# A change to a kernel

A Trainium2 kernel in raw Bass. Each change is traced through the code before it is run; then its result is given, and at the end why.

## The inputs

From the reference program:

~~~python
kernel_name = 'mk_conv_seq_d2_conv_nchw192_r2_380ab9'
~~~

The reference program's inputs, by name, type and shape:

~~~text
x: float32 [8, 96, 32, 32]
L0_conv_W_in: float32 [96, 384]
L0_conv_conv_w: float32 [192, 1, 4]
L0_conv_conv_b: float32 [192]
L0_conv_W_x: float32 [192, 38]
L0_conv_W_dt: float32 [6, 192]
L0_conv_b_dt: float32 [192]
L0_conv_A_log: float32 [192, 16]
L0_conv_D: float32 [192]
L0_conv_W_out: float32 [192, 96]
L0_conv_ln_g: float32 [96]
L0_conv_ln_b: float32 [96]
L1_conv_ln_g: float32 [96]
L1_conv_ln_b: float32 [96]
L1_conv_W_in: float32 [96, 384]
L1_conv_conv_w: float32 [192, 4]
L1_conv_conv_b: float32 [192]
L1_conv_W_xproj: float32 [192, 38]
L1_conv_W_dt: float32 [6, 192]
L1_conv_b_dt: float32 [192]
L1_conv_A_log: float32 [192, 16]
L1_conv_D: float32 [192]
L1_conv_W_out: float32 [192, 96]
~~~

## The kernel

This version passes the check below. Parts that the changes do not touch are left out, as marked.

~~~python
import numpy as np
import concourse.bass as bass
from concourse import mybir
from contextlib import ExitStack
B, C, H, W = 8, 96, 32, 32
T = H * W
DI = 2 * C
NS = 16
RANK = C // 16
TAPS = 4
P = 128
DM = DI - P
PAIRS = B // 2
HALF = T // 2
BIG = 1.0e34
EPS = 1e-5
ROWS, FWD, BWD = "rows", "fwd", "bwd"
LAYER = {ROWS: 0, FWD: 1, BWD: 1}
TILES = 3
B_ROWS = 2 * NS
SPLIT_ROWS = B_ROWS + 2 * RANK
C_AT = 64
X_ROWS = C_AT + 2 * NS
# ... lines 24 to 35 stand in the diff
        _at += _n
for _name, _n in [("ident", P), ("mean", C), ("centre", C), ("sel", 2 * NS), ("split", 2), ("ln", 4)]:
    _cols[_name, None] = (_at, _n)
# ... lines 39 to 44 stand in the diff
PE_ORDER = ("ahead", "sum_0", "jobs", "sum_1")
ACT_ORDER = ("ahead_a", "jobs")
# ... lines 47 to 64 stand in the diff
            out.append((at["dbl"][j] + n, name, j))
    out.append((at["dbl"][1] + 4, "bc_in", 0))
    for u in range(6):
        out.append((at["dt"][u], "dt", u))
    for k in range(TILES):
        out.append((at["exp"][k], "dt_exp", k))
        out.append((at["ln"][k], "dt_ln", k))
        out.append((at["u"][k], "u", k))
    if kind != BWD:
        for u in range(6):
            out.append((at["z"][u], "z", u))
            out.append((at["z"][u] + 1, "gate", u))
    return [(s, name, kind, pair, i) for s, name, i in sorted(out, key=lambda x: x[0])]
def fills_post(kind, pair, at=None):
    t = at or POST[kind]
    out = [(t["gated"][k], "gated", k) for k in range(TILES)]
    out += [(t["w_out"][c], "w_out", c) for c in range(4)]
    if kind == ROWS:
        out += [(t["centre"][c], "centre", c) for c in range(4)]
        out += [(t["var"][c], "var", c) for c in range(8)]
        out += [(t["log"][i], "log", i) for i in range(4)]
        out += [(t["rstd"][i], "rstd", i) for i in range(4)]
# ... lines 87 to 112 stand in the diff
        for f in fills:
            for s, *job in f:
                slots[s].append(tuple(job))
        return {"kind": kind, "pair": pair, "slots": slots}
    def alone(*fills):
        jobs = sorted((x for f in fills for x in f), key=lambda x: x[0])
        return {"kind": None, "slots": [[tuple(x[1:]) for x in jobs]]}
# ... lines 120 to 126 stand in the diff
        elif name == "skip" or name in LATER and i in LATER[name]:
            later.append((LATER[name][i], name, kind, pair, i))
        else:
            now.append((s, name, kind, pair, i))
    later.sort(key=lambda x: x[0])
    second = fills_prep(ROWS, 1, SECOND_ROWS)
    image = z_jobs(fills_prep(FWD, 0, FIRST_IMAGE), False)
    first_z = z_jobs(fills_prep(FWD, 0, FIRST_IMAGE), True)
    parts = [
        alone(now),
        item(ROWS, 0, later, second),
        item(ROWS, 1, fills_post(ROWS, 0, FAST_POST), [x for x in image if x[0] < STEPS]),
        alone([x for x in image if x[0] >= STEPS]),
    ]
    for p in range(1, PAIRS):
# ... lines 142 to 148 left out
        parts.append(item(FWD, p - 1, *fills))
        parts.append(item(BWD, p - 1, fills_prep(ROWS, p + 1) if p + 1 < PAIRS else fills_prep(FWD, p)))
    parts.append(item(FWD, PAIRS - 1, fills_post(BWD, PAIRS - 2), fills_prep(BWD, PAIRS - 1)))
    parts.append(item(BWD, PAIRS - 1))
    parts.append(alone(fills_post(BWD, PAIRS - 1)))
    step = unit = use = 0
    for part in parts:
        part["step"] = step
        if part["kind"]:
# ... lines 158 to 165 stand in the diff
    return parts
def build_program(nc, x, wpack, out):
    f32, bf16 = mybir.dt.float32, mybir.dt.bfloat16
    ALU, ACT = mybir.AluOpType, mybir.ActivationFunctionType
    PARTS = plan()
    ITEMS = [p for p in PARTS if p["kind"]]
    ALL_STEPS = STEPS * len(ITEMS)
    with ExitStack() as ctx:
        sb = lambda name, shape, dt=f32: ctx.enter_context(nc.sbuf_tensor(name, shape, dt))
        ps = lambda name, shape: ctx.enter_context(nc.psum_tensor(name, shape, f32))
        sem = lambda name: ctx.enter_context(nc.semaphore(name))
        wp = sb("wp", [P, NKEPT])
        sel = sb("sel", [C, 2, NS], bf16)
# ... lines 179 to 187 stand in the diff
        u_ab = sb("u_ab", [P, 2, T])
# ... lines 189 to 195 stand in the diff
        w_centre = sb("w_centre", [C, C])
        b_centre = sb("b_centre", [C, 1])
        w_sum = sb("w_sum", [P, 3])
        ring = sb("ring", [P, RING, T])
        c_ring = sb("c_ring", [P, C_RING, T])
        a_ring = sb("a_ring", [P, A_RING, T])
        eps = sb("eps", [C, 1])
        neg_a = sb("neg_a", [P, 2, 2 * NS])
        b_ps = ps("b_ps", [P, 2, T])
        y_ps = ps("y_ps", [P, T])
        bank = ps("bank", [P, 2, HALF])
        c_rows = nc.dram_tensor("c_rows", (2, 2, NS, T), f32, kind="Internal").ap()
        def col(name, layer=None):
            at, n = _cols[name, layer]
# ... lines 210 to 214 left out
        delta_of = lambda kind, pair, k: delta_ab[:, k, :] if k < 2 else delta_m[:, parity(kind, pair), :]
        u_of = lambda kind, pair, k: u_ab[:, k, :] if k < 2 else u_m[:, parity(kind, pair), :]
        def y_name(kind, pair):
            if kind == ROWS:
                return FWD if pair == 0 else ROWS
            return ROWS if pair == PAIRS - 1 else FWD
        yv_of = lambda kind, pair, k: yv[y_name(kind, pair)][:, k, :]
# ... lines 222 to 240 stand in the diff
        affine_done, s_split, s_sums = sem("affine_done"), sem("w_dt_split"), sem("w_sums")
        unit_of = {j[:4]: j[4] for p in PARTS for slot in p["slots"] for j in slot}
        c_uses, spread = [], [0] * C_RING
        for g in range(ALL_STEPS):
# ... lines 245 to 257 stand in the diff
            return x1 if kind != ROWS or pair == 1 else io
        BC_LOADS, DT_LOADS = 16 * 3, 16 * len(DT_TERMS)
        block = ctx.enter_context(nc.Block())
        def wait(eng, s, value):
            if value > 0:
                eng.wait_ge(s, value)
# ... lines 264 to 267 left out
        def walk(order, job, **phases):
            for n, part in enumerate(PARTS):
# ... lines 270 to 279 left out
                for s in range(STEPS):
                    for phase in order:
                        if phase == "jobs":
                            for j in part["slots"][s]:
                                job(*j)
                        elif phase in LEAD:
                            if s + LEAD[phase] < STEPS or PARTS[n + 1]["kind"]:
                                phases[phase](g0 + s + LEAD[phase])
                        else:
# ... lines 289 to 314 stand in the diff
                                     parts3[B_ROWS:SPLIT_ROWS, :, g, :]).then_inc(K["dt_loaded"][kind], 16)
                    for g in range(3):
                        sp.dma_start(both(b_in[B_ROWS * g:B_ROWS * (g + 1), slot, :]),
                                     parts3[0:B_ROWS, :, g, :]).then_inc(K["bc_loaded"][kind], 16)
                elif name == "w_out" and kind == BWD:
                    b, j = i // 2, i % 2
                    landed(sp, name, kind, pair, i)
                    sp.dma_start(half(out[2 * pair + b], j), half(io[:, b, :], j)).then_inc(out_stored, 16)
            def look_ahead_c(g):
# ... lines 324 to 326 left out
                rows = c_rows[parity(kind, pair)]
                if g % STEPS == 0:
                    sp.wait_ge(c_kept, 32 * (g // STEPS + 1))
                wait(sp, g_ready, g - C_RING + 1)
                c = c_ring[:, g % C_RING, :]
                if k < 2:
                    sp.dma_start(c, rows[k, n:n + 1, :].to_broadcast([P, T])).then_inc(c_spread[g % C_RING], 16)
                else:
                    for b in range(2):
                        sp.dma_start(c[b * DM:(b + 1) * DM, :],
                                     rows[b, n:n + 1, :].to_broadcast([DM, T])).then_inc(c_spread[g % C_RING], 16)
            walk(SP_ORDER, job, ahead_c=look_ahead_c)
# ... lines 339 to 345 stand in the diff
                return sel_m[:, n, :, :].rearrange("p b c -> p (b c)")
            def look_ahead(g):
                if g >= ALL_STEPS:
                    return
                kind, pair, k, n = step_at(g)
                if g % STEPS == 0:
                    pe.wait_ge(K["bc_loaded"][kind], BC_LOADS * (pair + 1))
                wait(pe, h_ready, g - 1)
                for j in range(2):
                    last = nc.tensor.matmul(half(b_ps[:, g % 2, :], j), pick(k, n), half(b_in[:, parity(kind, pair), :], j), start=True, stop=True)
                last.then_inc(b_ready, 1)
            def sum_half(g, j):
                n = g % NS
                pe.wait_ge(g_ready, g + 1)
                if n == 0:
                    wait(pe, y_taken, 2 * (g // NS - 1) + j + 1)
                nc.tensor.matmul(half(y_ps[:, :], j), ident, half(ring[:, g % RING, :], j),
                                 start=(n == 0), stop=(n == NS - 1)).then_inc(g_summed, 1)
            def sum_0(g):
                if g >= SUM_LAG:
                    sum_half(g - SUM_LAG, 0)
            def sum_1(g):
                if g >= SUM_LAG:
                    sum_half(g - SUM_LAG, 1)
                if g == ALL_STEPS - 1:
# ... lines 371 to 406 stand in the diff
                    pe.wait_ge(K["dt_loaded"][kind], DT_LOADS * (pair + 1))
                    product(unit, P, [(w_dt[:, layer, k, :], half(dt_in[:, :], j))])
                elif name == "w_out":
                    pe.wait_ge(gated_done[kind], 3 * (pair + 1))
                    w = by_batch("w_out", layer)
                    product(unit, C, [(w[0], half(yv_of(kind, pair, k), j)), (w[1 + k], half(yv_of(kind, pair, 2), j))])
                elif name == "centre":
                    pe.wait_ge(norm_done, 4 * pair + k + 1)
                    product(unit, C, [(w_centre[:, :], half(x1[:, k, :], j))])
                elif name == "var":
                    c = i % 4
                    landed(pe, "w_out" if i < 4 else "centre", kind, pair, c)
                    product(unit, C, [(col("mean")[0:C, :], half(squares(c // 2), c % 2))])
# ... lines 420 to 426 stand in the diff
            def look_ahead(g):
                if g >= ALL_STEPS:
                    return
                kind, pair, k, n = step_at(g)
                if n == 0:
                    act.wait_ge(K["set_ready"][kind], 3 * pair + nth(k))
                wait(act, h_ready, g - A_RING + 1)
                nc.scalar.activation(a_ring[:, g % A_RING, :], delta_of(kind, pair, k), ACT.Exp,
                                     scale=neg_a[:, LAYER[kind], m_of(k) * NS + n:m_of(k) * NS + n + 1]).then_inc(a_ready, 1)
            loaded = [None]
            def table(name):
                if loaded[0] != name:
# ... lines 439 to 496 stand in the diff
                    table("natural_log_exp_and_others")
                    act.wait_ge(K["dt_exp"][kind], 3 * pair + nth(i))
                    nc.scalar.activation(d, d, ACT.Ln, bias=1.0).then_inc(K["dt_logged"][kind], 1)
                elif name == "w_out":
# ... lines 501 to 520 stand in the diff
                    act.wait_ge(logged, 4 * pair + i + 1)
                    nc.scalar.activation(squares(b), squares(b), ACT.Exp, scale=-0.5).then_inc(rstd_done, 1)
                elif name == "affine":
                    act.wait_ge(norm_done, 4 * pair + 2 + i + 1)
                    ln = col("ln")
                    nc.scalar.activation(x1[:, i, :], x1[:, i, :], ACT.Identity, scale=ln[0:C, 2:3],
                                         bias=ln[0:C, 3:4]).then_inc(affine_done, 1)
# ... lines 528 to 539 stand in the diff
                for b in range(2):
                    last = nc.vector.tensor_copy(sel_m[:, :, b, :],
                                                 sel[:, b, :].rearrange("p (n o) -> p n o", o=1).to_broadcast([C, NS, P // 2]))
                last.then_inc(s_sel, 1)
                for layer in range(2):
                    f = ring[0:DT_ROWS, layer, 0:3 * P]
                    hi = ring[0:DT_ROWS, 2 + layer, 0:3 * P // 2].bitcast(bf16)
                    part = w_dt[:, layer, :, :].rearrange("p k c -> p (k c)")
                    masks = col("split")[0:DT_ROWS, :]
                    nc.vector.tensor_copy(hi, f).then_inc(s_split, 1)
                    dve.wait_ge(s_split, 4 * layer + 1)
                    nc.vector.scalar_tensor_tensor(out=f, in0=hi, scalar=masks[:, 0:1], in1=f, op0=ALU.mult, op1=ALU.add).then_inc(s_split, 1)
                    dve.wait_ge(s_split, 4 * layer + 2)
                    nc.vector.tensor_copy(hi, f).then_inc(s_split, 1)
                    dve.wait_ge(s_split, 4 * layer + 3)
                    nc.vector.scalar_tensor_tensor(out=part, in0=hi, scalar=masks[:, 1:2], in1=f, op0=ALU.mult, op1=ALU.add).then_inc(s_split, 1)
                wo = col("w_out", 0).rearrange("p (v c) -> p v c", v=3)
                nc.vector.tensor_reduce(w_sum[:, :], wo, mybir.AxisListType.X, ALU.add).then_inc(s_sums, 1)
                dve.wait_ge(s_sums, 1)
                nc.vector.tensor_scalar(w_sum[:, :], w_sum[:, :], -1.0 / C, None, ALU.mult).then_inc(s_sums, 1)
                dve.wait_ge(s_sums, 2)
                for v in range(3):
                    last = nc.vector.tensor_scalar(wo[:, v, :], wo[:, v, :], w_sum[:, v:v + 1], None, ALU.add)
                last.then_inc(s_sums, 1)
                nc.vector.tensor_scalar(w_centre[:, :], col("centre")[0:C, :], col("ln")[0:C, 0:1], None, ALU.mult)
# ... lines 565 to 569 left out
                last = nc.vector.tensor_scalar(neg_a[:, :, :], neg_a[:, :, :], -1.0, None, ALU.mult)
                last.then_inc(s_const, 1)
            def look_ahead(g):
# ... lines 573 to 575 left out
                if n == 0:
                    dve.wait_ge(K["set_ready"][kind], 3 * pair + nth(k))
                dve.wait_ge(b_ready, g + 1)
                b = b_ps[:, g % 2, :]
                nc.vector.tensor_tensor(b, u_of(kind, pair, k), b, ALU.mult).then_inc(b_used, 1)
            def take(tile, j):
                it = ITEMS[tile // TILES]
                kind, pair, k = it["kind"], it["pair"], tile % TILES
                if j == 0:
                    dve.wait_ge(K["skip_done"][kind], 3 * pair + k + 1)
                    if kind == FWD:
                        dve.wait_ge(K["skip_done"][BWD], 3 * pair + k + 1)
                    if kind == BWD:
                        dve.wait_ge(y_taken, 2 * (tile - TILES + 1))
                dve.wait_ge(g_summed, 2 * NS * (tile + 1) - 1 + j)
                y = half(yv_of(kind, pair, k), j)
                nc.vector.tensor_tensor(y, y, half(y_ps[:, :], j), ALU.add).then_inc(y_taken, 1)
# ... lines 593 to 595 left out
            def scan(g):
# ... lines 597 to 599 left out
                wait(dve, g_summed, 2 * (g - RING + 1))
# ... lines 601 to 603 left out
                nc.vector.tensor_tensor_scan(out=h, data0=a, data1=b, initial=0.0,
                                             op0=ALU.mult, op1=ALU.add).then_inc(h_ready, 1)
            def take_last(g):
                if g == ALL_STEPS - 1:
                    for j in range(2):
                        take(g // NS, j)
            def job(name, kind, pair, i, unit, use):
# ... lines 611 to 659 stand in the diff
        def _(pool):
            def product(g):
                pool.wait_ge(h_ready, g + 1)
                pool.wait_ge(c_spread[g % C_RING], c_uses[g])
                r = ring[:, g % RING, :]
                nc.gpsimd.tensor_tensor(r, r, c_ring[:, g % C_RING, :], ALU.mult).then_inc(g_ready, 1)
            def job(name, kind, pair, i, unit, use):
                if name == "u":
                    d, u = delta_of(kind, pair, i), u_of(kind, pair, i)
                    pool.wait_ge(K["dt_logged"][kind], 3 * pair + nth(i))
                    nc.gpsimd.tensor_tensor(d, d, u, ALU.add).then_inc(K["dt_added"][kind], 1)
                    pool.wait_ge(K["dt_added"][kind], 3 * pair + nth(i))
                    if kind != ROWS:
                        nc.gpsimd.tensor_tensor(u, d, xs[:, i, :], ALU.mult).then_inc(K["set_ready"][kind], 1)
                        return
                    nc.gpsimd.tensor_tensor(u, d, xs[:, i, :], ALU.mult).then_inc(u_done, 1)
                    pool.wait_ge(u_done, 3 * pair + nth(i))
                    starts = d.rearrange("p (s t) -> p s t", t=W)[:, :, 0:1]
# ... lines 678 to 684 stand in the diff
                    b = i % 2
                    pool.wait_ge(rstd_done, 4 * pair + i + 1)
                    nc.gpsimd.tensor_tensor(x1[:, b, :], x1[:, b, :], squares(b), ALU.mult).then_inc(norm_done, 1)
            def tile_of(kind, pair):
                return TILES * ordinal[kind, pair]
            walk(("product", "jobs"), job, product=product)
def pack(inputs):
    wp = np.zeros((P, NCOL), np.float32)
    def put(name, layer, a, row=0, at=0):
        c = _cols[name, layer][0] + at
        wp[row:row + a.shape[0], c:c + a.shape[1]] = a
# ... lines 696 to 705 stand in the diff
                put("w_dbl", layer, w[:P], 0, b * X_ROWS + at)
                put("w_dbl", layer, w[P:], b * DM, 2 * X_ROWS + at)
            for q in range(len(DT_TERMS)):
                put("w_dt", layer, w_dt[:, :P], RANK * (2 * q + b), b * P)
                put("w_dt", layer, w_dt[:, P:], RANK * (2 * q + b), 2 * P + b * DM)
        put("w_out", layer, w_out[:P])
        put("w_out", layer, w_out[P:], 0, C)
        put("w_out", layer, w_out[P:], DM, 2 * C)
        rows = np.concatenate([g("conv_w").reshape(DI, TAPS), g("conv_b")[:, None], g("b_dt")[:, None], g("D")[:, None]], axis=1)
# ... lines 715 to 733 left out
def kernel(**inputs):
# ... lines 735 to 739 left out
    wpack = nc.dram_tensor("wpack", (P, NCOL), mybir.dt.float32, kind="ExternalInput").ap()
# ... lines 741 to 744 left out
~~~

## The check

Each version is built for the chip and then run in the instruction-level simulator with its race detector on. The run must end, and the outputs must be finite and agree with the reference within bounds. A version can fail by a data race, a semaphore race, a deadlock, NaN or inf, wrong values, a read of memory that it has not written, or a refusal by the build. The simulator fills memory that was never written with NaN and refuses most reads of bytes that still belong to an earlier tile.

## Change 1, to the kernel above

~~~diff
--- before.py
+++ after.py
@@ -24,12 +24,12 @@
 DT_TERMS = ((0, 0), (0, 1), (1, 0), (1, 1), (0, 2), (2, 0))
 DT_ROWS = 2 * RANK * len(DT_TERMS)
 STEPS = TILES * NS
-RING = 4
+RING = 5
 C_RING = 4
 C_LEAD = 3
 A_RING = 3
 _cols, _at = {}, 0
-for _name, _n in [("w_xr", 3 * P), ("w_z", 3 * P), ("w_dbl", 3 * X_ROWS), ("w_out", 3 * C),
+for _name, _n in [("w_z", 3 * P), ("w_dbl", 3 * X_ROWS), ("w_out", 3 * C),
                   ("small", 2 * 7), ("a_log", 2 * NS)]:
     for _layer in range(2):
         _cols[_name, _layer] = (_at, _n)
@@ -39,6 +39,11 @@
     _at += _n
 NKEPT = _at
 for _layer in range(2):
+    _cols["w_xr", _layer] = (_at, DI)
+    _at += DI
+    _cols["taps", _layer] = (_at, TAPS * DI)
+    _at += TAPS * DI
+for _layer in range(2):
     _cols["w_dt", _layer] = (_at, 3 * P)
     _at += 3 * P
 NCOL = _at
@@ -47,18 +52,15 @@
 SP_ORDER = ("ahead_c", "jobs")
 DVE_ORDER = ("take_0", "scan", "take_1", "ahead", "jobs", "last")
 LEAD = {"ahead": 1, "ahead_c": C_LEAD, "ahead_a": 2}
-SUM_LAG = 2
+SUM_LAG = 3
 def fills_prep(kind, pair, at=None):
     at = at or PREP
     out = []
     for u in range(6):
-        out.append((at["xr"][u], "xr", u))
+        out.append((at["xr"][u], "xr_first", u))
+        out.append((at["xr"][u] + 1, "xr", u))
+        out.append((at["xr"][u] + 2, "silu", u))
     for k in range(TILES):
-        for m in range(TAPS - 1):
-            out.append((at["conv"][k] + m, "conv", 3 * k + m))
-        for j in range(2):
-            out.append((at["tanh"][k] + j, "tanh", 2 * k + j))
-            out.append((at["tanh"][k] + 1 + j, "silu", 2 * k + j))
         out.append((at["skip"][k], "skip", k))
     for j in range(2):
         for n, name in enumerate(("dbl", "split_hi", "split_mid", "split_lo")):
@@ -87,26 +89,26 @@
         out += [(t["norm"][i], "norm", i) for i in range(4)]
         out += [(t["affine"][i], "affine", i) for i in range(2)]
     return [(s, name, kind, pair, i) for s, name, i in sorted(out, key=lambda x: x[0])]
-PREP = dict(xr=(0, 1, 2, 2, 5, 5), conv=(2, 4, 6), tanh=(5, 7, 9), skip=(12, 15, 15), dbl=(12, 15),
-            dt=(20, 21, 32, 32, 26, 24), exp=(24, 36, 29), ln=(28, 37, 31), u=(29, 40, 32),
-            z=(15, 17, 17, 19, 20, 21))
-POST = {ROWS: dict(gated=(2, 2, 7), w_out=(9, 9, 11, 14), var=(15, 15, 17, 18, 33, 34, 35, 35),
+PREP = dict(xr=(0, 2, 4, 6, 8, 10), skip=(14, 16, 16), dbl=(13, 16),
+            dt=(22, 23, 34, 34, 27, 26), exp=(26, 38, 31), ln=(30, 39, 33), u=(31, 42, 34),
+            z=(18, 20, 22, 24, 25, 28))
+POST = {ROWS: dict(gated=(2, 2, 7), w_out=(12, 13, 15, 17), var=(19, 20, 20, 21, 33, 34, 35, 35),
                    log=(30, 30, 38, 39), rstd=(31, 31, 42, 44), norm=(31, 31, 43, 44), centre=(33, 33, 33, 34),
                    affine=(44, 46)),
-        BWD: dict(gated=(0, 2, 4), w_out=(7, 7, 7, 9))}
+        BWD: dict(gated=(0, 2, 4), w_out=(11, 12, 13, 14))}
 LATER = {"skip": (0, 1, 2), "dt": {4: 1, 5: 2, 2: 6, 3: 7},
          "dt_exp": {2: 3, 1: 9}, "dt_ln": {2: 3, 1: 9}, "u": {2: 4, 1: 10}}
-LATER_Z = (11, 15, 17, 24, 35, 35)
-SECOND_ROWS = dict(xr=(12, 13, 14, 14, 15, 16), conv=(13, 15, 17), tanh=(15, 17, 19), skip=(26, 28, 30),
-                   dbl=(23, 24), dt=(31, 32, 38, 39, 32, 33), exp=(32, 40, 33), ln=(32, 42, 33),
-                   u=(32, 42, 34), z=(36, 38, 39, 40, 40, 43))
+LATER_Z = (8, 9, 10, 24, 30, 32)
+SECOND_ROWS = dict(xr=(12, 14, 16, 18, 20, 22), skip=(26, 28, 30),
+                   dbl=(25, 28), dt=(34, 35, 38, 39, 36, 37), exp=(36, 40, 38), ln=(37, 42, 39),
+                   u=(38, 43, 39), z=(36, 37, 39, 40, 41, 43))
 FAST_POST = dict(gated=(1, 2, 4), w_out=(6, 7, 9, 9), var=(7, 9, 9, 9, 17, 18, 20, 21), log=(9, 11, 20, 21),
                  rstd=(11, 13, 22, 22), norm=(11, 13, 22, 24), centre=(14, 14, 16, 16), affine=(23, 26))
-FIRST_IMAGE = dict(xr=(28, 28, 30, 30, 31, 32), conv=(28, 30, 33), tanh=(31, 33, 35), skip=(42, 43, 45),
-                   dbl=(38, 39), dt=(44, 45, 47, 49, 45, 46), exp=(46, 49, 48), ln=(48, 53, 48),
-                   u=(58, 60, 59), z=(4, 4, 5, 6, 7, 8))
+FIRST_IMAGE = dict(xr=(28, 29, 31, 32, 34, 35), skip=(42, 43, 45),
+                   dbl=(38, 41), dt=(47, 48, 50, 52, 48, 49), exp=(49, 52, 51), ln=(51, 56, 51),
+                   u=(61, 63, 62), z=(1, 3, 5, 7, 9, 11))
 CONSTANTS = 18.5
-BANKED = {"constants", "xr", "z", "dbl", "dt", "w_out", "centre", "var"}
+BANKED = {"constants", "xr_first", "z", "dbl", "dt", "w_out", "centre", "var"}
 def plan():
     def item(kind, pair, *fills):
         slots = [[] for _ in range(STEPS)]
@@ -120,7 +122,7 @@
     load = lambda pair, slot: [(slot, "load", ROWS, pair, 0)]
     z_jobs = lambda fills, them: [x for x in fills if (x[1] in ("z", "gate")) == them]
     now, later = load(0, -2) + load(1, -1) + [(CONSTANTS, "constants", ROWS, 0, 0)], []
-    first = dict(PREP, xr=(0, 1, 2, 3, 4, 5), conv=(2, 4, 6), tanh=(5, 7, 9), dbl=(12, 13), z=LATER_Z)
+    first = dict(PREP, xr=(0, 1, 2, 3, 4, 5), dbl=(12, 13), z=LATER_Z)
     for s, name, kind, pair, i in fills_prep(ROWS, 0, first):
         if name in ("z", "gate"):
             later.append((s, name, kind, pair, i))
@@ -158,8 +160,8 @@
             step += STEPS
         for slot in part["slots"]:
             for n, (name, kind, pair, i) in enumerate(slot):
-                takes = name in BANKED and not (name == "xr" and kind == BWD)
-                tanh = name in ("tanh", "z")
+                takes = name in BANKED
+                tanh = name in ("xr", "z")
                 slot[n] = (name, kind, pair, i, unit if takes else None, use if tanh else None)
                 unit += takes
                 use += tanh
@@ -179,9 +181,9 @@
         sel_m = sb("sel_m", [C, NS, 2, P // 2], bf16)
         io = sb("io", [C, 2, T])
         x1 = sb("x1", [C, 2, T])
-        xr = sb("xr", [P, TILES, T])
+        scratch = sb("scratch", [C, 2, T])
+        w_conv = sb("w_conv", [C, 2, TAPS, DI])
         xs = sb("xs", [P, TILES, T])
-        th = sb("th", [P, 2, HALF])
         yv = {k: sb(f"yv_{k}", [P, TILES, T]) for k in (ROWS, FWD)}
         sz = {k: sb(f"sz_{k}", [P, TILES, T]) for k in (ROWS, FWD)}
         delta_ab = sb("delta_ab", [P, 2, T])
@@ -189,7 +191,7 @@
         delta_m = sb("delta_m", [P, 2, T])
         u_m = sb("u_m", [P, 2, T])
         b_in = sb("b_in", [C, 2, T], bf16)
-        dbl = sb("dbl", [X_ROWS, 2, HALF])
+        c_out = sb("c_out", [X_ROWS, 2, HALF])
         parts3 = sb("parts3", [SPLIT_ROWS, 2, 3, HALF], bf16)
         dt_in = sb("dt_in", [DT_ROWS, T], bf16)
         w_dt = sb("w_dt_parts", [DT_ROWS, 2, 3, P], bf16)
@@ -222,19 +224,20 @@
         sz_of = lambda kind, pair, k: sz[y_name(kind, pair)][:, k, :]
         half = lambda ap, j: ap[:, j * HALF:(j + 1) * HALF]
         m_of = lambda k: 0 if k < 2 else 1
-        squares = lambda b: xr[0:C, b, :]
+        squares = lambda b: scratch[:, b, :]
         s_sel, s_w, s_const, s_nega = sem("sel_made"), sem("weights_in"), sem("constants_ready"), sem("a_made")
-        s_halved = sem("small_halved")
+        s_halved, s_taps, taps_in = sem("small_halved"), sem("taps_folded"), sem("taps_in")
         b_ready, b_used = sem("b_ready"), sem("b_used")
         c_spread, c_kept = [sem(f"c_spread_{i}") for i in range(C_RING)], sem("c_kept")
         a_ready, h_ready = sem("a_ready"), sem("h_ready")
         g_ready, g_summed, y_taken = sem("g_ready"), sem("g_summed"), sem("y_taken")
-        produced, evacuated = sem("bank_produced"), sem("bank_evacuated")
+        produced = [sem(f"bank_produced_{i}") for i in range(2)]
+        evacuated = [sem(f"bank_evacuated_{i}") for i in range(2)]
         K = {n: {k: sem(f"{n}_{k}") for k in LAYER} for n in (
-            "conv_done", "skip_done", "hi_done", "mid_ready", "lo_done", "bc_loaded", "dt_loaded",
+            "skip_done", "hi_done", "mid_ready", "c_cut", "hi_ready", "bc_loaded", "dt_loaded",
             "dt_exp", "dt_logged", "dt_added", "set_ready")}
-        xr_ready, u_done = sem("xr_ready_bwd"), sem("u_done_rows")
-        th_ready, th_used = sem("tanh_ready"), sem("tanh_used")
+        u_done = sem("u_done_rows")
+        th_ready = sem("tanh_ready")
         gated_done = {k: sem(f"gated_done_{k}") for k in (ROWS, BWD)}
         x_loaded = [sem(f"x_loaded_{i}") for i in range(2)]
         out_stored, logged, rstd_done, norm_done = sem("out_stored"), sem("logged"), sem("rstd_done"), sem("norm_done")
@@ -245,13 +248,17 @@
             spread[g % C_RING] += 2 if g % STEPS // NS == 2 else 1
             c_uses.append(16 * spread[g % C_RING])
         use_of = {j[:4]: j[5] for p in PARTS for slot in p["slots"] for j in slot}
-        made = {"silu": "tanh", "gate": "z"}
-        order = [use_of[made[j[0]], *j[1:4]] for p in PARTS for slot in p["slots"] for j in slot if j[0] in made]
-        assert order == sorted(order)
-        def halved(eng, name, kind, pair, i):
-            eng.wait_ge(th_used, use_of[made[name], kind, pair, i] + 1)
-        def landed(eng, name, kind, pair, i):
-            eng.wait_ge(evacuated, unit_of[name, kind, pair, i] + 1)
+        made = {"silu": "xr", "gate": "z"}
+        takes = lambda name: "xr_first" if name in ("xr", "silu") else "z" if name == "gate" else name
+        def unit_for(name, kind, pair, i):
+            return unit_of[takes(name), kind, pair, i]
+        def landed(eng, name, kind, pair, *which):
+            last = {}
+            for i in which:
+                u = unit_for(name, kind, pair, i)
+                last[u % 2] = max(last.get(u % 2, 0), u // 2 + 1)
+            for b in sorted(last):
+                eng.wait_ge(evacuated[b], last[b])
         ready_order = {k: sorted(range(TILES), key=lambda t: (PREP["u"][t], t)) for k in LAYER}
         nth = lambda k: ready_order[ROWS].index(k) + 1
         def source(kind, pair):
@@ -289,26 +296,32 @@
                             phases[phase](g0 + s)
         @block.sync
         def _(sp):
+            taps = lambda layer: wpack[0:C, _cols["taps", layer][0]:_cols["taps", layer][0] + TAPS * DI]
             sp.dma_start(wp[:, :], wpack[:, 0:NKEPT]).then_inc(s_w, 16)
+            sp.dma_start(w_conv[:, 0, :, :], taps(0).rearrange("p (m c) -> p m c", m=TAPS)).then_inc(s_w, 16)
+            for layer in range(2):
+                at = _cols["w_xr", layer][0]
+                sp.dma_start(a_ring[0:C, 0, layer * DI:(layer + 1) * DI], wpack[0:C, at:at + DI]).then_inc(s_w, 16)
+            sp.dma_start(w_conv[:, 1, :, :], taps(1).rearrange("p (m c) -> p m c", m=TAPS)).then_inc(taps_in, 16)
             sp.dma_start(ring[0:DT_ROWS, 0:2, 0:3 * P],
-                         wpack[0:DT_ROWS, NKEPT:].rearrange("p (l c) -> p l c", l=2)).then_inc(s_w, 16)
+                         wpack[0:DT_ROWS, _cols["w_dt", 0][0]:].rearrange("p (l c) -> p l c", l=2)).then_inc(s_w, 16)
             def job(name, kind, pair, i, unit, use):
                 if name == "load":
                     dst = source(kind, pair)
                     if pair > 1:
                         if pair > 2:
-                            landed(sp, "z", ROWS, pair - 1, 5)
+                            landed(sp, "z", ROWS, pair - 1, 4, 5)
                         wait(sp, out_stored, 64 * (pair - 2))
                     for b in range(2):
                         sp.dma_start(dst[:, b, :], x[2 * pair + b]).then_inc(x_loaded[pair % 2], 16)
                 elif name == "bc_in":
                     slot = parity(kind, pair)
-                    landed(sp, "dbl", kind, pair, 1)
+                    sp.wait_ge(K["c_cut"][kind], 2 * (pair + 1))
                     wait(sp, g_ready, STEPS * (ordinal[kind, pair] - 1))
                     for h in range(2):
                         sp.dma_start(half(c_rows[slot].rearrange("b n t -> (b n) t"), h),
-                                     dbl[C_AT:X_ROWS, h, :]).then_inc(c_kept, 16)
-                    sp.wait_ge(K["lo_done"][kind], 2 * (pair + 1))
+                                     c_out[C_AT:X_ROWS, h, :]).then_inc(c_kept, 16)
+                    landed(sp, "dbl", kind, pair, 0, 1)
                     both = lambda dst: dst.rearrange("p (j t) -> p j t", j=2)
                     for q, (g, _) in enumerate(DT_TERMS):
                         sp.dma_start(both(dt_in[2 * RANK * q:2 * RANK * (q + 1), :]),
@@ -339,7 +352,7 @@
             sp.wait_ge(out_stored, 64 * PAIRS)
         @block.tensor
         def _(pe):
-            pe.wait_ge(s_w, 32)
+            pe.wait_ge(s_w, 80)
             def pick(k, n):
                 if k < 2:
                     return sel[:, k, n:n + 1].to_broadcast([C, P])
@@ -371,36 +384,68 @@
                     for left in range(g - SUM_LAG + 1, g + 1):
                         for j in range(2):
                             sum_half(left, j)
+            def room(unit):
+                wait(pe, evacuated[unit % 2], unit // 2)
             def product(unit, rows, terms):
-                wait(pe, evacuated, unit - 1)
+                room(unit)
                 for n, (w, m) in enumerate(terms):
                     last = nc.tensor.matmul(bank[0:rows, unit % 2, :], w, m, start=(n == 0), stop=(n == len(terms) - 1))
-                last.then_inc(produced, 1)
+                last.then_inc(produced[unit % 2], 1)
+            def convolve(unit, kind, pair, k, j, shifts):
+                layer, src = LAYER[kind], source(kind, pair)
+                if k < 2:
+                    parts = [(0, P, k * 0, k)]
+                else:
+                    parts = [(b * DM, DM, P, b) for b in range(2)]
+                for d in shifts:
+                    for row, rows, at, b in parts:
+                        w = w_conv[:, layer, TAPS - 1 - d, at:at + rows]
+                        o = bank[row:row + rows, unit % 2, :]
+                        x_b = src[:, b, :]
+                        if kind == ROWS:
+                            o = o.rearrange("p (s t) -> p s t", t=W)[:, :, d:W]
+                            m = half(x_b, j).rearrange("p (s t) -> p s t", t=W)[:, :, 0:W - d]
+                        elif kind == FWD:
+                            lo = d if j == 0 else 0
+                            o, m = o[:, lo:HALF], x_b[:, j * HALF + lo - d:(j + 1) * HALF - d]
+                        else:
+                            hi = HALF - d if j == 1 else HALF
+                            o, m = o[:, 0:hi], x_b[:, j * HALF + d:j * HALF + hi + d]
+                        last = nc.tensor.matmul(o, w, m, start=(d == 0), stop=(d == TAPS - 1))
+                return last
             def by_batch(name, layer, rows=P):
                 w = col(name, layer).rearrange("p (v c) -> p v c", v=3)
                 return [w[0:rows, v, :] for v in range(3)]
             def job(name, kind, pair, i, unit, use):
                 layer = LAYER[kind]
                 k, j = i // 2, i % 2
-                if name in ("xr", "z") and unit is not None:
-                    src = source(kind, pair)
-                    if name == "xr" and i == 0:
+                if name == "xr_first":
+                    if i == 0:
                         if kind == ROWS:
                             pe.wait_ge(x_loaded[pair % 2], 32 * (pair // 2 + 1))
                         else:
                             pe.wait_ge(affine_done, 2 * (pair + 1))
-                    w = by_batch("w_xr" if name == "xr" else "w_z", layer, C)
+                        if kind != BWD and pair == 0:
+                            pe.wait_ge(s_taps, layer + 1)
+                    room(unit)
+                    convolve(unit, kind, pair, k, j, (0, 1))
+                elif name == "xr":
+                    u = unit_for(name, kind, pair, i)
+                    convolve(u, kind, pair, k, j, (2, 3)).then_inc(produced[u % 2], 1)
+                elif name == "z":
+                    src = source(kind, pair)
+                    w = by_batch("w_z", layer, C)
                     if k < 2:
                         product(unit, P, [(w[0], half(src[:, k, :], j))])
                     else:
                         product(unit, P, [(w[1 + b], half(src[:, b, :], j)) for b in range(2)])
                 elif name == "constants":
-                    wait(pe, evacuated, unit - 1)
+                    room(unit)
                     nc.tensor.matmul(bank[0:C, unit % 2, 0:1], col("centre")[0:C, :], col("ln")[0:C, 1:2],
-                                     start=True, stop=True).then_inc(produced, 1)
+                                     start=True, stop=True).then_inc(produced[unit % 2], 1)
                     pe.wait_ge(s_const, 1)
                 elif name == "dbl":
-                    halved(pe, "silu", kind, pair, 5)
+                    landed(pe, "silu", kind, pair, i, 2 + i, 4 + i)
                     w = by_batch("w_dbl", layer)
                     product(unit, X_ROWS, [(w[k], half(xs[:, k, :], i)) for k in range(TILES)])
                 elif name == "dt":
@@ -420,7 +465,7 @@
             walk(PE_ORDER, job, ahead=look_ahead, sum_0=sum_0, sum_1=sum_1)
         @block.scalar
         def _(act):
-            act.wait_ge(s_w, 32)
+            act.wait_ge(s_w, 80)
             for layer in range(2):
                 nc.scalar.activation(neg_a[:, layer, :], col("a_log", layer), ACT.Exp).then_inc(s_nega, 1)
             act.wait_ge(s_halved, 1)
@@ -439,58 +484,53 @@
                     nc.scalar.preload_act_table_set(name)
                     loaded[0] = name
             def full(unit):
-                act.wait_ge(produced, unit + 1)
+                act.wait_ge(produced[unit % 2], unit // 2 + 1)
                 return bank[:, unit % 2, :]
-            def tanh(src, use, **kw):
-                table("exp_and_others")
-                wait(act, th_used, use - 1)
-                return nc.scalar.activation(th[:, use % 2, :], src, ACT.Tanh, **kw).then_inc(th_ready, 1)
+            def empty(unit, last):
+                last.then_inc(evacuated[unit % 2], 1)
             def job(name, kind, pair, i, unit, use):
                 layer = LAYER[kind]
                 k, j = i // 2, i % 2
                 sm = small[layer]
                 if name == "xr":
-                    src = half(xr[:, k, :], j)
                     if ordinal[kind, pair] and j == 0:
                         before = ITEMS[ordinal[kind, pair] - 1]
                         act.wait_ge(K["set_ready"][before["kind"]], 3 * before["pair"] + nth(k))
-                    if unit is not None:
-                        src = full(unit)
-                        nc.scalar.activation(half(xr[:, k, :], j), src, ACT.Copy)
-                    nc.scalar.activation(half(xs[:, k, :], j), src, ACT.Identity, scale=sm[:, m_of(k), 3:4],
-                                         bias=sm[:, m_of(k), 4:5]).then_inc(xr_ready if unit is None else evacuated, 1)
-                elif name == "tanh":
-                    act.wait_ge(K["conv_done"][kind], 9 * pair + 3 * (k + 1))
-                    tanh(half(xs[:, k, :], j), use)
+                    src = full(unit_for(name, kind, pair, i))
+                    table("exp_and_others")
+                    bias = sm[:, m_of(k), 4:5]
+                    nc.scalar.activation(half(xs[:, k, :], j), src, ACT.Identity, bias=bias)
+                    nc.scalar.activation(src, src, ACT.Tanh, bias=bias).then_inc(th_ready, 1)
                 elif name == "skip" and kind != BWD:
-                    halved(act, "silu", kind, pair, 2 * i + 1)
+                    landed(act, "silu", kind, pair, 2 * i, 2 * i + 1)
                     nc.scalar.activation(yv_of(kind, pair, i), xs[:, i, :], ACT.Identity,
                                          scale=sm[:, m_of(i), 6:7]).then_inc(K["skip_done"][kind], 1)
                 elif name == "z":
                     src = full(unit)
-                    tanh(src, use, scale=0.5)
-                    nc.scalar.activation(half(sz_of(kind, pair, k), j), src, ACT.Copy).then_inc(evacuated, 1)
+                    table("exp_and_others")
+                    nc.scalar.activation(half(sz_of(kind, pair, k), j), src, ACT.Copy)
+                    nc.scalar.activation(src, src, ACT.Tanh, scale=0.5).then_inc(th_ready, 1)
                 elif name == "dbl":
-                    src = full(unit)[0:X_ROWS, :]
-                    nc.scalar.activation(parts3[:, i, 0, :], src[0:SPLIT_ROWS, :], ACT.Copy)
-                    nc.scalar.activation(dbl[:, i, :], src, ACT.Copy).then_inc(evacuated, 1)
+                    src = full(unit)
+                    nc.scalar.activation(c_out[C_AT:X_ROWS, i, :], src[C_AT:X_ROWS, :], ACT.Copy).then_inc(K["c_cut"][kind], 1)
+                    nc.scalar.activation(parts3[:, i, 0, :], src[0:SPLIT_ROWS, :], ACT.Copy).then_inc(K["hi_ready"][kind], 1)
                 elif name == "constants":
-                    nc.scalar.activation(b_centre[:, :], full(unit)[0:C, 0:1], ACT.Copy).then_inc(evacuated, 1)
+                    empty(unit, nc.scalar.activation(b_centre[:, :], full(unit)[0:C, 0:1], ACT.Copy))
                     act.wait_ge(s_const, 1)
                 elif name == "split_mid":
                     act.wait_ge(K["hi_done"][kind], 2 * pair + i + 1)
-                    nc.scalar.activation(parts3[:, i, 1, :], dbl[0:SPLIT_ROWS, i, :], ACT.Copy).then_inc(K["mid_ready"][kind], 1)
+                    u = unit_for("dbl", kind, pair, i)
+                    nc.scalar.activation(parts3[:, i, 1, :], bank[0:SPLIT_ROWS, u % 2, :], ACT.Copy).then_inc(K["mid_ready"][kind], 1)
                 elif name == "dt":
                     src = full(unit)
                     if k < 2:
                         wait(act, b_used, STEPS * (ordinal[kind, pair] - 1) + NS * (k + 1))
                     bias = sm[:, m_of(k), 5:6]
                     nc.scalar.activation(half(u_of(kind, pair, k), j), src, ACT.Relu, bias=bias)
-                    nc.scalar.activation(half(delta_of(kind, pair, k), j), src, ACT.Abs, bias=bias).then_inc(evacuated, 1)
+                    empty(unit, nc.scalar.activation(half(delta_of(kind, pair, k), j), src, ACT.Abs, bias=bias))
                 elif name == "dt_exp":
                     d = delta_of(kind, pair, i)
-                    for h in range(2):
-                        landed(act, "dt", kind, pair, 2 * i + h)
+                    landed(act, "dt", kind, pair, 2 * i, 2 * i + 1)
                     nc.scalar.activation(d, d, ACT.Exp, scale=-1.0).then_inc(K["dt_exp"][kind], 1)
                 elif name == "dt_ln":
                     d = delta_of(kind, pair, i)
@@ -501,20 +541,20 @@
                     src = full(unit)[0:C, :]
                     if kind == ROWS:
                         nc.scalar.activation(half(x1[:, k, :], j), src, ACT.Copy)
-                        nc.scalar.activation(half(squares(k), j), src, ACT.Square).then_inc(evacuated, 1)
+                        empty(unit, nc.scalar.activation(half(squares(k), j), src, ACT.Square))
                     else:
-                        nc.scalar.activation(half(io[:, k, :], j), src, ACT.Copy).then_inc(evacuated, 1)
+                        empty(unit, nc.scalar.activation(half(io[:, k, :], j), src, ACT.Copy))
                 elif name == "centre":
                     src = full(unit)[0:C, :]
                     nc.scalar.activation(half(x1[:, k, :], j), src, ACT.Identity, bias=b_centre[:, :])
-                    nc.scalar.activation(half(squares(k), j), src, ACT.Square, bias=b_centre[:, :]).then_inc(evacuated, 1)
+                    empty(unit, nc.scalar.activation(half(squares(k), j), src, ACT.Square, bias=b_centre[:, :]))
                 elif name == "var":
                     c = i % 4
-                    nc.scalar.activation(half(squares(c // 2), c % 2), full(unit)[0:C, :], ACT.Copy).then_inc(evacuated, 1)
+                    empty(unit, nc.scalar.activation(half(squares(c // 2), c % 2), full(unit)[0:C, :], ACT.Copy))
                 elif name == "log":
                     b = i % 2
                     table("natural_log_exp_and_others")
-                    landed(act, "var", kind, pair, 2 * i + 1)
+                    landed(act, "var", kind, pair, 2 * i, 2 * i + 1)
                     nc.scalar.activation(squares(b), squares(b), ACT.Ln, bias=eps[:, :]).then_inc(logged, 1)
                 elif name == "rstd":
                     b = i % 2
@@ -528,12 +568,19 @@
             walk(ACT_ORDER, job, ahead_a=look_ahead)
         @block.vector
         def _(dve):
-            dve.wait_ge(s_w, 32)
+            dve.wait_ge(s_w, 80)
             nc.vector.memset(eps[:, :], EPS)
             for layer in range(2):
                 w = small[layer][:, :, 0:5]
                 last = nc.vector.tensor_scalar(w, w, 0.5, None, ALU.mult)
             last.then_inc(s_halved, 1)
+            def fold(layer):
+                w_l = w_conv[:, layer, :, :]
+                x_l = a_ring[0:C, 0:1, layer * DI:(layer + 1) * DI].to_broadcast([C, TAPS, DI])
+                nc.vector.scalar_tensor_tensor(out=w_l, in0=w_l, scalar=0.5, in1=x_l, op0=ALU.mult, op1=ALU.mult).then_inc(s_taps, 1)
+            fold(0)
+            dve.wait_ge(taps_in, 16)
+            fold(1)
             def constants():
                 nc.vector.tensor_copy(sel[:, :, :], col("sel")[0:C, :].rearrange("p (b n) -> p b n", b=2)).then_inc(s_sel, 1)
                 dve.wait_ge(s_sel, 1)
@@ -611,49 +658,36 @@
                 layer = LAYER[kind]
                 k, j = i // 2, i % 2
                 sm = small[layer]
-                if name == "conv":
-                    k, m = i // 3, i % 3
-                    d = TAPS - 1 - m
-                    if m == 0 and kind == BWD:
-                        dve.wait_ge(xr_ready, 6 * pair + 2 * (k + 1))
-                    elif m == 0:
-                        landed(dve, "xr", kind, pair, 2 * k + 1)
-                    else:
-                        dve.wait_ge(K["conv_done"][kind], 9 * pair + i)
-                    acc, src = xs[:, k, :], xr[:, k, :]
-                    if kind == ROWS:
-                        acc = acc.rearrange("p (s t) -> p s t", t=W)[:, :, d:W]
-                        src = src.rearrange("p (s t) -> p s t", t=W)[:, :, 0:W - d]
-                    elif kind == FWD:
-                        acc, src = acc[:, d:T], src[:, 0:T - d]
-                    else:
-                        acc, src = acc[:, 0:T - d], src[:, d:T]
-                    nc.vector.scalar_tensor_tensor(out=acc, in0=src, scalar=sm[:, m_of(k), m:m + 1], in1=acc,
-                                                   op0=ALU.mult, op1=ALU.add).then_inc(K["conv_done"][kind], 1)
+                if name == "silu":
+                    u, q = unit_for(name, kind, pair, i), use_of["xr", kind, pair, i]
+                    dve.wait_ge(th_ready, q + 1)
+                    v = half(xs[:, k, :], j)
+                    nc.vector.scalar_tensor_tensor(out=v, in0=bank[:, u % 2, :], scalar=1.0, in1=v,
+                                                   op0=ALU.add, op1=ALU.mult).then_inc(evacuated[u % 2], 1)
+                elif name == "gate":
+                    u, q = unit_for(name, kind, pair, i), use_of["z", kind, pair, i]
+                    dve.wait_ge(th_ready, q + 1)
+                    v = half(sz_of(kind, pair, k), j)
+                    nc.vector.scalar_tensor_tensor(out=v, in0=bank[:, u % 2, :], scalar=1.0, in1=v,
+                                                   op0=ALU.add, op1=ALU.mult).then_inc(evacuated[u % 2], 1)
                 elif name == "constants":
                     constants()
-                elif name in ("silu", "gate"):
-                    q = use_of[made[name], kind, pair, i]
-                    dve.wait_ge(th_ready, q + 1)
-                    if name == "gate":
-                        landed(dve, "z", kind, pair, i)
-                    v = half(xs[:, k, :] if name == "silu" else sz_of(kind, pair, k), j)
-                    nc.vector.scalar_tensor_tensor(out=v, in0=th[:, q % 2, :], scalar=1.0, in1=v,
-                                                   op0=ALU.add, op1=ALU.mult).then_inc(th_used, 1)
                 elif name == "skip" and kind == BWD:
                     dve.wait_ge(K["skip_done"][FWD], 3 * pair + i + 1)
-                    halved(dve, "silu", kind, pair, 2 * i + 1)
+                    landed(dve, "silu", kind, pair, 2 * i, 2 * i + 1)
                     y = yv_of(kind, pair, i)
                     nc.vector.scalar_tensor_tensor(out=y, in0=xs[:, i, :], scalar=sm[:, m_of(i), 6:7], in1=y,
                                                    op0=ALU.mult, op1=ALU.add).then_inc(K["skip_done"][kind], 1)
                 elif name == "split_hi":
-                    landed(dve, "dbl", kind, pair, i)
-                    v = dbl[0:SPLIT_ROWS, i, :]
+                    u = unit_for("dbl", kind, pair, i)
+                    dve.wait_ge(K["hi_ready"][kind], 2 * pair + i + 1)
+                    v = bank[0:SPLIT_ROWS, u % 2, :]
                     nc.vector.tensor_tensor(v, v, parts3[:, i, 0, :], ALU.subtract).then_inc(K["hi_done"][kind], 1)
                 elif name == "split_lo":
+                    u = unit_for("dbl", kind, pair, i)
                     dve.wait_ge(K["mid_ready"][kind], 2 * pair + i + 1)
-                    nc.vector.tensor_tensor(parts3[:, i, 2, :], dbl[0:SPLIT_ROWS, i, :], parts3[:, i, 1, :],
-                                            ALU.subtract).then_inc(K["lo_done"][kind], 1)
+                    nc.vector.tensor_tensor(parts3[:, i, 2, :], bank[0:SPLIT_ROWS, u % 2, :], parts3[:, i, 1, :],
+                                            ALU.subtract).then_inc(evacuated[u % 2], 1)
             walk(DVE_ORDER, job, ahead=look_ahead, take_0=lambda g: take_at(g, 0), take_1=lambda g: take_at(g, 1),
                  scan=scan, last=take_last)
         @block.gpsimd
@@ -678,7 +712,7 @@
                     nc.gpsimd.memset(starts, BIG).then_inc(K["set_ready"][kind], 1)
                 elif name == "gated":
                     pool.wait_ge(y_taken, 2 * (tile_of(kind, pair) + i + 1))
-                    halved(pool, "gate", ROWS if kind == ROWS else FWD, pair, 5)
+                    landed(pool, "gate", ROWS if kind == ROWS else FWD, pair, 2 * i, 2 * i + 1)
                     y = yv_of(kind, pair, i)
                     nc.gpsimd.tensor_tensor(y, y, sz_of(kind, pair, i), ALU.mult).then_inc(gated_done[kind], 1)
                 elif name == "norm":
@@ -696,10 +730,12 @@
     for layer, pre in enumerate(("L0_conv_", "L1_conv_")):
         g = lambda n: np.asarray(inputs[pre + n])
         w_in, w_x, w_dt, w_out = g("W_in"), g("W_x" if layer == 0 else "W_xproj"), g("W_dt"), g("W_out")
-        for name, w in (("w_xr", w_in[:, :DI]), ("w_z", w_in[:, DI:])):
-            put(name, layer, w[:, :P])
-            put(name, layer, w[:, P:], 0, P)
-            put(name, layer, w[:, P:], 0, 2 * P + DM)
+        w_z = w_in[:, DI:]
+        put("w_z", layer, w_z[:, :P])
+        put("w_z", layer, w_z[:, P:], 0, P)
+        put("w_z", layer, w_z[:, P:], 0, 2 * P + DM)
+        put("w_xr", layer, w_in[:, :DI])
+        put("taps", layer, np.broadcast_to(g("conv_w").reshape(DI, TAPS).T.reshape(1, TAPS * DI), (C, TAPS * DI)))
         bb, cc, dt = w_x[:, RANK:RANK + NS], w_x[:, RANK + NS:], w_x[:, :RANK]
         for b in range(2):
             for at, w in ((NS * b, bb), (C_AT + NS * b, cc), (B_ROWS + RANK * b, dt)):
~~~

### Trace

1. The hunks, in order.
- `RING` 4→5, `SUM_LAG` 2→3. `w_xr` leaves the kept columns; `w_xr` and `taps` get columns before `w_dt`.
- `fills_prep`: `xr_first`, `xr`, `silu` at consecutive slots; `conv` and `tanh` go. Slot tables move.
- `takes` and `tanh` flags: `xr_first` takes the bank; `xr` and `z` count tanh uses.
- Buffers: `xr`, `th`, `dbl` go; `scratch`, `w_conv`, `c_out` come; `ring` grows.
- Semaphores: `produced` and `evacuated` per bank; `c_cut`, `hi_ready`, `s_taps`, `taps_in` come; `th_used`, `xr_ready`, `conv_done`, `lo_done` go.
- SP loads the taps; `s_w` waits are 80.
- PE `convolve`; ACT tanh in place in PSUM; DVE `fold`, `silu`, `gate` and the splits on the bank; Pool waits on `landed`; `pack` changes.

2. Loads. `s_w` gets `wp`, `w_conv` layer 0, two `w_xr` loads and `w_dt`: 5·16 = 80, exactly the waited total. Layer 1 taps use `taps_in`, awaited at 16 before `fold(1)`. `wpack[0:DT_ROWS, _cols["w_dt", 0][0]:]` spans 2·384 columns, matching `l=2`. Could ACT overwrite `a_ring` slot 0 while `fold(1)` reads it? ACT's `constants` job waits for `s_const`, which DVE raises after both folds. Closed.

3. Space per partition. Removed: 12288 (`xr`) + 4096 (`th`) + 4096 (`dbl`) + 3072 (`w_xr` in `wp`) = 23552. Added: 8192 (`scratch`) + 6144 (`w_conv`) + 4096 (`c_out`) + 4096 (`ring`) = 22528. The total falls by 1024 bytes.

4. Algebra. `fold` makes 0.5·tap·W_in. `w_conv[..., TAPS - 1 - d, ...]` pairs tap m with shift 3−m, as the old `d = TAPS - 1 - m` did. The bias column is halved by `small[layer][:, :, 0:5]`. So `xs` holds v/2, the bank tanh(v/2), and (tanh+1)·v/2 is silu. The gate still forms (tanh(z/2)+1)·z, as before.

5. Ranges with d=3. FWD j=0: output 3:512, input 0:509. FWD j=1: output 0:512, input 509:1021. BWD j=0: input 3:515. BWD j=1: output 0:509, input 515:1024. ROWS: 16 segments, output 3:32, input 0:29. All agree in length and stay inside.

6. Does `start=(d == 0)` for two batches at k=2 destroy the first sum? The parts write partitions 0–63 and 64–127, with starts at d=0. The Trainium skill's PSUM page says the bits clear per bank and written quadrant, so these groups are independent. The d=0 write covers all 512 columns, so partial writes at d=1..3 add to live data.

7. Between `xr_first` and `xr`, can a same-bank unit intervene on PE? At most one new unit may be issued. PREP: first at 10, `xr` at 11; BWD `w_out` 0 at 11 is one unit, in the other bank. First program: slot 1 gives `xr` 0 then first 1; slot 2 `xr` 1 then first 2, which needs `silu` 0, whose matmuls are issued. First image z at 1,3,...,11 puts one z beside each pending xr. Closed on the printed fills.

8. Counts. Each unit raises `produced[u % 2]` once and `evacuated[u % 2]` once: `silu`, `gate`, `split_lo`, or ACT's `empty`. `room` waits for u//2, so bank 0 gives unit 0→0, unit 2→1, unit 20→10. Unit u+2 cannot be produced before u is evacuated, so increments from ACT and DVE cannot trade places. `landed` keeps one maximum per bank.

9. Bank lag on dbl: dbl at 13 and 16, low parts at 16 and 19; z0 at 18 needs dbl 0, z1 at 20 needs dbl 1. Second rows: dt5 and z1 at 37, z1 needs gate z0 at DVE slot 37; DVE's `ahead` there needs `b_ready` for step 38, which PE issues at the head of its slot 37. No cycle. Normal z: dt5 at 26 needs gate z3 at 25; dt4 at 27 needs gate z4 at 26. With ROWS post, slot 13 holds `w_out` 1 and dbl 0. If post is listed first, dbl 1 at slot 16 needs low part 0 at DVE slot 16 and progresses. If prep came first, `w_out` 2 at 15 would need DVE slot 16, whose `ahead` needs PE slot 16. That fill order stands in omitted lines 142–148; the printed final item lists post first.

10. Lag. Scan g waits for 2(g−4) sums: steps through g−5, slot g%5's former data. For g=16, 24 sums; PE has 25 by its slot-15 jobs. The tail sums g−2, g−1, g. `take_at` is omitted; its timing cannot be decided.

11. ACT and DVE on one bank. `xr`: `Identity` reads `src`, `Tanh` overwrites it, then `th_ready`; DVE waits q+1. The first ACT read precedes the in-place write on the same queue, which the skill's PSUM page calls strict FIFO; its input is not produced by the preceding ACT op. Only ACT raises `th_ready`, and in use order. `dbl`: two ACT reads, `hi_ready`, DVE subtract, `hi_done`, ACT copy, `mid_ready`, DVE subtract, `evacuated`. Every handover waits. Each DVE op has one PSUM input and fp32 PSUM output.

12. Longer life of `x1`: BWD `xr` now reads it at slots 0–11. ROWS post writes `x1` from `w_out` at 12, after `produced` from matmuls behind the convolution on PE, which complete in program order. First z ends at 11 too. `yv`: BWD `w_out` at 11–14, skips at 14, 16, 16; skip 0 touches tile 0, last read by `w_out` 1, already drained by ACT at 12; `w_out` 3 is drained at 14 before skips 1 and 2.

13. `c_out`: SP waits `c_cut` 2(pair+1) before storing rows 64–95. The next rewrite lies at slot 13 or later of the next item, where ACT's `h_ready` waits imply products that used `c_spread`, issued after `c_kept`. `parts3` loads wait for both low parts through `landed`. Closed.

14. Weighing: no certain fault is found. Residual risks are a slot deadlock through omitted fill order or `take_at`, and the unwaited same-queue read then write in PSUM. The riskiest new access is DVE's use of tanh in the bank, closed by `dve.wait_ge(th_ready, q + 1)`. The forecast is that the version passes.

Verdict before the run: it passes the check (chance of passing: 80 in 100).

### Result

The version passed the check. It also gave the right result on a Trainium2 chip.

## Why change 1 passed

A near version deadlocked:

~~~text
DeadlockException: Deadlock detected!
simulate(): machine quiescent with 48 timeline(s) still parked — deadlock:
  core 0 I-114: parked on SemWait { wait: SyncWait { sync_type: semaphore, id: 116, ant_name: Some("g_ready"), wait_mode: sem_ge_imm, wait_value: Some(17), wait_reg: None }, receive_overhead_ns: 0 }
  core 0 I-13643: parked on SemWait { wait: SyncWait { sync_type: semaphore, id: 115, ant_name: Some("h_ready"), wait_mode: sem_ge_imm, wait_value: Some(17), wait_reg: None }, receive_overhead_ns: 8 }
[cut]
~~~

From that version to this one (the hunks that bear on the fault; 3 others are left out):

~~~diff
--- before.py
+++ after.py
@@ -60,5 +60,5 @@
         out.append((at["xr"][u], "xr_first", u))
         out.append((at["xr"][u] + 1, "xr", u))
-        out.append((at["xr"][u] + 3, "silu", u))
+        out.append((at["xr"][u] + 2, "silu", u))
     for k in range(TILES):
         out.append((at["skip"][k], "skip", k))
@@ -90,22 +90,22 @@
         out += [(t["affine"][i], "affine", i) for i in range(2)]
     return [(s, name, kind, pair, i) for s, name, i in sorted(out, key=lambda x: x[0])]
-PREP = dict(xr=(0, 2, 4, 6, 8, 10), skip=(14, 16, 16), dbl=(14, 16),
+PREP = dict(xr=(0, 2, 4, 6, 8, 10), skip=(14, 16, 16), dbl=(13, 16),
             dt=(22, 23, 34, 34, 27, 26), exp=(26, 38, 31), ln=(30, 39, 33), u=(31, 42, 34),
             z=(18, 20, 22, 24, 25, 28))
-POST = {ROWS: dict(gated=(2, 2, 7), w_out=(12, 13, 15, 17), var=(18, 18, 20, 21, 33, 34, 35, 35),
+POST = {ROWS: dict(gated=(2, 2, 7), w_out=(12, 13, 15, 17), var=(19, 20, 20, 21, 33, 34, 35, 35),
                    log=(30, 30, 38, 39), rstd=(31, 31, 42, 44), norm=(31, 31, 43, 44), centre=(33, 33, 33, 34),
                    affine=(44, 46)),
-        BWD: dict(gated=(0, 2, 4), w_out=(12, 13, 14, 15))}
+        BWD: dict(gated=(0, 2, 4), w_out=(11, 12, 13, 14))}
 LATER = {"skip": (0, 1, 2), "dt": {4: 1, 5: 2, 2: 6, 3: 7},
          "dt_exp": {2: 3, 1: 9}, "dt_ln": {2: 3, 1: 9}, "u": {2: 4, 1: 10}}
-LATER_Z = (11, 13, 15, 22, 30, 35)
-SECOND_ROWS = dict(xr=(12, 14, 15, 17, 18, 20), skip=(26, 28, 30),
-                   dbl=(25, 26), dt=(32, 33, 38, 39, 34, 35), exp=(34, 40, 36), ln=(35, 42, 36),
-                   u=(36, 42, 37), z=(36, 37, 39, 40, 41, 43))
+LATER_Z = (8, 9, 10, 24, 30, 32)
+SECOND_ROWS = dict(xr=(12, 14, 16, 18, 20, 22), skip=(26, 28, 30),
+                   dbl=(25, 28), dt=(34, 35, 38, 39, 36, 37), exp=(36, 40, 38), ln=(37, 42, 39),
+                   u=(38, 43, 39), z=(36, 37, 39, 40, 41, 43))
 FAST_POST = dict(gated=(1, 2, 4), w_out=(6, 7, 9, 9), var=(7, 9, 9, 9, 17, 18, 20, 21), log=(9, 11, 20, 21),
                  rstd=(11, 13, 22, 22), norm=(11, 13, 22, 24), centre=(14, 14, 16, 16), affine=(23, 26))
 FIRST_IMAGE = dict(xr=(28, 29, 31, 32, 34, 35), skip=(42, 43, 45),
-                   dbl=(40, 41), dt=(46, 47, 49, 51, 47, 48), exp=(48, 51, 50), ln=(50, 55, 50),
-                   u=(60, 62, 61), z=(4, 4, 5, 6, 7, 8))
+                   dbl=(38, 41), dt=(47, 48, 50, 52, 48, 49), exp=(49, 52, 51), ln=(51, 56, 51),
+                   u=(61, 63, 62), z=(1, 3, 5, 7, 9, 11))
 CONSTANTS = 18.5
 BANKED = {"constants", "xr_first", "z", "dbl", "dt", "w_out", "centre", "var"}
~~~

The narrow place is the two-bank rotation. PE's `room(unit)` holds a unit until the unit two earlier is evacuated. PE issues `ahead` for step s+1 at the head of slot s. DVE runs its own `ahead` for s+1 before its slot s jobs. A PE job may therefore need a DVE job of its own slot, but not of a later one. This rule comes from the code.

The near version has `xr=(12, 14, 15, 17, 18, 20)`, `silu` at +3 and `LATER_Z = (11, 13, ...)`. Units run z0 (11), xr0 (12), z1 (13), xr1 (14). xr1 needs xr0's bank, freed by `silu` 0 in DVE slot 15. Before that job DVE waits for `b_ready` 17, issued at the head of PE slot 15, behind the blocked slot 14. Step 16's scan never runs, so `h_ready` stays at 16 and `g_ready` at 16. Both parked waits ask for 17. I-114 is likely SP's `look_ahead_c(20)`; the cut message does not name the pair.

Here `(at["xr"][u] + 2, "silu", u)` with `xr=(12, 14, 16, 18, 20, 22)` and `LATER_Z = (8, 9, 10, 24, 30, 32)` holds it. xr1 at 14 needs `gate` 2 at 11, and xr2 at 16 needs `silu` 0 at 14. The +2 alone would still leave the old xr2 at 15 needing `silu` 1 at 16 (not run).

The trace in hindsight. The forecast was right. Step 9 decided it: it applied the slot rule correctly to the prep and second-row tables. One sentence of step 11 is false: of the DVE ops on the bank only `split_hi` writes PSUM; `silu` and `gate` write fp32 to SBUF and `split_lo` writes bf16 to SBUF. This does not touch the verdict, since each has one PSUM input and the one PSUM output is fp32. Also, step 9 did not walk first-item slots 8 to 16, where the near version locks, and step 7 looked at intervening units without checking when `silu` frees each bank for `SECOND_ROWS`. Steps 7, 9 and 10 rest in part on left-out lines: the mixed fills and `take_at`. The result settles the doubts about fill order, `take_at` and ACT's read before its in-place write for the simulator; the separate correct chip run supports them there for that run. Recounts agree: 80 on `s_w`, 1024 bytes less, 24 sums needed with 25 present.

To carry over. When a PSUM bank's release moves to a scheduled DVE job, list the merged units of every item and check that the release of unit u−2 lies no later than unit u's PE slot, given that each engine's look-ahead precedes its jobs.
